# A change to a kernel

A Trainium2 kernel in Tile for eight cores. Each change is traced through the code before it is run; then its result is given, and at the end why.

## The reference

~~~python
import numpy as np
import jax
import jax.numpy as jnp
def _softmax(x, axis=-1):
    return jax.nn.softmax(x, axis=axis)
def _gelu(x):
    return jax.nn.gelu(x, approximate=True)
def _silu(x):
    return jax.nn.silu(x)
def _sigmoid(x):
    return jax.nn.sigmoid(x)
def _layernorm(x, axis=-1, eps=1e-05):
    m = jnp.mean(x, axis=axis, keepdims=True)
    v = jnp.var(x, axis=axis, keepdims=True)
    return (x - m) / jnp.sqrt(v + eps)
def _scatter_add(tgt, idx, src, axis=0):
    return tgt.at[idx].add(src)
def _segment_sum(src, seg, n):
    return jax.ops.segment_sum(src, seg, n)
kernel_name = 'mk_sandwich_d1_jaxref_r4_2120cc'
def setup_float32(seed: int=0):
    np.random.seed(seed)
    _w = jnp.asarray
    def _L0_attn_setup():
        import jax, jax.numpy as jnp
        import numpy as np
        DIM = 512
        HIDDEN = 1024
        BATCH = 4
        SEQ = 512
        key = jax.random.key(0)
        ks = jax.random.split(key, 4)
        scale_in = 1.0 / np.sqrt(DIM)
        scale_out = 1.0 / np.sqrt(HIDDEN)
        return {'x': jax.random.normal(ks[0], (BATCH, SEQ, DIM), dtype=jnp.float32), 'W_in': jax.random.normal(ks[1], (HIDDEN, DIM), dtype=jnp.float32) * scale_in, 'b_in': jnp.zeros((HIDDEN,), dtype=jnp.float32), 'W_out': jax.random.normal(ks[2], (DIM, HIDDEN), dtype=jnp.float32) * scale_out, 'b_out': jnp.zeros((DIM,), dtype=jnp.float32), 'gamma': jnp.ones((HIDDEN,), dtype=jnp.float32), 'beta': jnp.zeros((HIDDEN,), dtype=jnp.float32)}
    _L0_attn_in = _L0_attn_setup()
    def _L0_ffn_setup():
        import jax, jax.numpy as jnp
        import numpy as np
        B, S, H, I = (1, 64, 512, 1536)
        def _quantized_matmul(x, w, scale):
            wq = w.astype(jnp.float8_e4m3fn).astype(x.dtype)
            y = jnp.einsum('bsi,io->bso', x, wq)
            return y * scale
        key = jax.random.key(0)
        ks = jax.random.split(key, 7)
        return {'x': jax.random.normal(ks[0], (B, S, H), dtype=jnp.float32), 'gate_w': jax.random.normal(ks[1], (H, I), dtype=jnp.float32) * 0.02, 'up_w': jax.random.normal(ks[2], (H, I), dtype=jnp.float32) * 0.02, 'down_w': jax.random.normal(ks[3], (I, H), dtype=jnp.float32) * 0.02, 'gate_scale': jax.random.uniform(ks[4], (I,), dtype=jnp.float32, minval=0.5, maxval=1.5), 'up_scale': jax.random.uniform(ks[5], (I,), dtype=jnp.float32, minval=0.5, maxval=1.5), 'down_scale': jax.random.uniform(ks[6], (H,), dtype=jnp.float32, minval=0.5, maxval=1.5)}
    _L0_ffn_in = _L0_ffn_setup()
    _d = {'L0_attn_x': _L0_attn_in['x'], 'L0_attn_W_in': _L0_attn_in['W_in'], 'L0_attn_b_in': _L0_attn_in['b_in'], 'L0_attn_W_out': _L0_attn_in['W_out'], 'L0_attn_b_out': _L0_attn_in['b_out'], 'L0_attn_gamma': _L0_attn_in['gamma'], 'L0_attn_beta': _L0_attn_in['beta'], 'L0_ffn_gate_w': _L0_ffn_in['gate_w'], 'L0_ffn_up_w': _L0_ffn_in['up_w'], 'L0_ffn_down_w': _L0_ffn_in['down_w'], 'L0_ffn_gate_scale': _L0_ffn_in['gate_scale'], 'L0_ffn_up_scale': _L0_ffn_in['up_scale'], 'L0_ffn_down_scale': _L0_ffn_in['down_scale']}
    _x0 = _d['L0_attn_x']
    _d['L0_attn_x'] = jax.random.normal(jax.random.fold_in(jax.random.key(0), 1), (2, 1024, 512), dtype=_x0.dtype)
    del _x0
    return _d
def reference_float32(L0_attn_x, L0_attn_W_in, L0_attn_b_in, L0_attn_W_out, L0_attn_b_out, L0_attn_gamma, L0_attn_beta, L0_ffn_gate_w, L0_ffn_up_w, L0_ffn_down_w, L0_ffn_gate_scale, L0_ffn_up_scale, L0_ffn_down_scale):
    def _L0_attn_ref(x, W_in, b_in, W_out, b_out, gamma, beta):
        import jax, jax.numpy as jnp
        import numpy as np
        DIM = 512
        HIDDEN = 1024
        BATCH = 4
        SEQ = 512
        u = jnp.einsum('bsd,hd->bsh', x, W_in) + b_in
        def step(state, u_t):
            s = jnp.tanh(u_t + state * gamma + beta)
            return (s, s)
        init = jnp.zeros((x.shape[0], W_in.shape[0]), dtype=x.dtype)
        _, states = jax.lax.scan(step, init, jnp.swapaxes(u, 0, 1))
        states = jnp.swapaxes(states, 0, 1)
        y = jnp.einsum('bsh,dh->bsd', states, W_out) + b_out
        return y
    def _L0_ffn_ref(x, gate_w, up_w, down_w, gate_scale, up_scale, down_scale):
        import jax, jax.numpy as jnp
        import numpy as np
        B, S, H, I = (1, 64, 512, 1536)
        def _quantized_matmul(x, w, scale):
            wq = w.astype(jnp.float8_e4m3fn).astype(x.dtype)
            y = jnp.einsum('bsi,io->bso', x, wq)
            return y * scale
        gate = jax.nn.silu(_quantized_matmul(x, gate_w, gate_scale))
        up = _quantized_matmul(x, up_w, up_scale)
        fuse = gate * up
        return _quantized_matmul(fuse, down_w, down_scale)
    x = L0_attn_x
    x = x + _layernorm(_L0_attn_ref(_layernorm(x, axis=-1), L0_attn_W_in, L0_attn_b_in, L0_attn_W_out, L0_attn_b_out, L0_attn_gamma, L0_attn_beta), axis=-1)
    x = x + _layernorm(_L0_ffn_ref(_layernorm(x, axis=-1), L0_ffn_gate_w, L0_ffn_up_w, L0_ffn_down_w, L0_ffn_gate_scale, L0_ffn_up_scale, L0_ffn_down_scale), axis=-1)
    return x
_drawn_inputs = setup_float32
def setup_float32(seed=0):
    import zlib
    import numpy as np
    out = dict(_drawn_inputs(seed))
    spreads = {'L0_attn_b_in': (0.0, 0.1),
     'L0_attn_b_out': (0.0, 0.1),
     'L0_attn_gamma': (1.0, 0.2),
     'L0_attn_beta': (0.0, 0.1)}
    factors = {}
    for name, (base, spread) in spreads.items():
        noise = np.random.default_rng([zlib.crc32(name.encode()), seed]).standard_normal(out[name].shape)
        drawn = base * np.exp(spread * noise) if base else spread * noise
        out[name] = jnp.asarray(drawn.astype(out[name].dtype))
    for name, factor in factors.items():
        out[name] = (out[name] * factor).astype(out[name].dtype)
    return out
def setup_inputs():
    return {k: jnp.asarray(v).astype(jnp.bfloat16) for k, v in setup_float32(0).items()}
def reference(**inputs):
    out = reference_float32(**{k: v.astype(jnp.float32) for k, v in inputs.items()})
    return jax.tree.map(lambda v: v.astype(jnp.bfloat16), out)
~~~

## The kernel

This version passes the check below.

~~~python
import itertools
import numpy as np
import concourse.bass as bass
from concourse import mybir
from concourse.kernels.custom_comms.operand import get_peer_info
from concourse.libnrt import PhysicalAddress, logical_to_physical_core_id
from concourse.masks import make_identity
BF = mybir.dt.bfloat16
F32 = mybir.dt.float32
I32 = mybir.dt.int32
U16 = mybir.dt.uint16
ACT = mybir.ActivationFunctionType
OP = mybir.AluOpType
L = 8
H = L // 2
WARM = 64
TOK = 256
MEET = 4
HALO = WARM + L
HC = HALO // L
T = HALO + TOK
C = TOK // L
CC = C + 1
TC = HC + C
NS = 4
EARLY = 3
EPS = 1e-5
NQ = 1536
WORDER = (("d", 0), ("g", 0), ("g", 1), ("d", 1), ("g", 2), ("g", 3), ("d", 2), ("u", 0), ("u", 1), ("d", 3), ("u", 2), ("u", 3))
def input_shard_spec():
    return {}
def kernel(tc, ins, outs):
    nc = tc.nc
    x, out = ins["L0_attn_x"], outs[0]
    xf = x[:, :, :].rearrange("b s d -> (b s) d")
    w_in, w_out = ins["L0_attn_W_in"], ins["L0_attn_W_out"]
    pid_sp = nc.sync.partition_id()
    mask_np = np.ones((8, 128), np.float32)
    mask_np[0] = 0.0
    mask_np[4] = 0.0
    mask_dram = nc.inline_tensor(mask_np)
    with tc.tile_pool(name="const", bufs=1) as cp, tc.tile_pool(name="work", bufs=2) as wp, \
            tc.tile_pool(name="psz", bufs=5, space=bass.MemoryType.PSUM) as ppz, \
            tc.tile_pool(name="psb", bufs=3, space=bass.MemoryType.PSUM) as ppb, \
            tc.manual_schedule():
        def psz(shape, dt, nm):
            return ppz.tile(shape, dt, name=nm, tag="z")
        def psb(shape, dt, nm):
            return ppb.tile(shape, dt, name=nm, tag="b")
        winT = [cp.tile([128, 4, 256], BF, name=f"winT{i}") for i in range(4)]
        woT = cp.tile([128, 8, 512], BF, name="woT")
        xt = [cp.tile([128, 512], BF, name=f"xt{i}") for i in range(2)]
        xh = cp.tile([HALO, 512], BF, name="xh")
        def half_rows(v, h):
            return v.rearrange("(c h e) d -> h c e d", h=2, e=H)[h]
        nc.scalar.dma_start_transpose(out=winT[0][:], in_=w_in[:256, :])
        nc.sync.dma_start(out=xt[0][:], in_=half_rows(xf[bass.ds(pid_sp * TOK, TOK), :], 0))
        nc.sync.dma_start(out=xt[1][:], in_=half_rows(xf[bass.ds(pid_sp * TOK, TOK), :], 1))
        hoff = (pid_sp * TOK + (2048 - HALO)) % 2048
        nc.sync.dma_start(out=xh[:], in_=xf[bass.ds(hoff, HALO), :])
        mask = cp.tile([128, 1], F32, name="mask")
        nc.sync.dma_start(out=mask[:], in_=mask_dram[bass.ds(pid_sp, 1), :].rearrange("o p -> p o"))
        for i in range(1, 4):
            nc.sync.dma_start_transpose(out=winT[i][:], in_=w_in[256 * i:256 * i + 256, :])
        nc.sync.dma_start_transpose(out=woT[:], in_=w_out[:, :])
        bout = cp.tile([128, 512], BF, name="bout")
        nc.gpsimd.memset(bout[:], 0.0)
        nc.sync.dma_start(out=bout[:1, :], in_=ins["L0_attn_b_out"][:].rearrange("(o d) -> o d", o=1))
        gw = ins["L0_ffn_gate_w"][:, :].rearrange("(k p) i -> p k i", p=128)
        uw = ins["L0_ffn_up_w"][:, :].rearrange("(k p) i -> p k i", p=128)
        dw = ins["L0_ffn_down_w"][:, :].rearrange("(k p) h -> p k h", p=128)
        raw = {}
        dsc = cp.tile([128, 512], BF, name="dsc")
        for nm, k in WORDER:
            t = cp.tile([128, NQ], BF, name=f"raw{nm}{k}")
            if nm == "d":
                nc.sync.dma_start(out=t[:].rearrange("p (a h) -> p a h", a=3), in_=dw[:, 3 * k:3 * k + 3, :])
            else:
                nc.sync.dma_start(out=t[:], in_=(gw if nm == "g" else uw)[:, k, :])
            raw[nm, k] = t
        nc.sync.dma_start(out=dsc[:], in_=ins["L0_ffn_down_scale"][:].rearrange("(o d) -> o d", o=1).broadcast_to([128, 512]))
        ident = cp.tile([128, 128], BF, name="ident")
        make_identity(nc, ident[:])
        vec = cp.tile([48, 128], BF, name="vec")
        for nm, r0, n in (("L0_attn_gamma", 0, 8), ("L0_attn_b_in", 8, 8), ("L0_attn_beta", 16, 8),
                          ("L0_ffn_gate_scale", 24, 12), ("L0_ffn_up_scale", 36, 12)):
            nc.gpsimd.dma_start(out=vec[r0:r0 + n, :], in_=ins[nm][:].rearrange("(g p) -> g p", p=128))
        zero = cp.tile([128, 512], BF, name="zero")
        nc.vector.memset(zero[:], 0.0)
        stall = cp.tile([128, 9, 9], F32, name="stall")
        nc.vector.memset(stall[:], 0.0)
        nc.vector.memset(stall[:, :, 8:9], 512 * EPS)
        ystall = cp.tile([128, 3, 15], F32, name="ystall")
        nc.vector.memset(ystall[:], 0.0)
        nc.vector.memset(ystall[:, :, 14:15], 512 * EPS)
        mvall = cp.tile([128, 9, 2], F32, name="mvall")
        rsall = cp.tile([128, 9], F32, name="rsall")
        mhalf = cp.tile([128, 1], F32, name="mhalf")
        nc.vector.memset(mhalf[:], -0.5)
        ones = cp.tile([128, 128], BF, name="ones")
        nc.vector.memset(ones[:], 1.0)
        onef = cp.tile([128, 1], F32, name="onef")
        nc.vector.memset(onef[:], 1.0)
        init = cp.tile([128, 2, CC], BF, name="init")
        nc.gpsimd.memset(init[:], 0.0)
        def spin(n, cols=512):
            wu = psz([128, 512], F32, "wu")
            for _ in range(n):
                nc.tensor.matmul(wu[:, :cols], lhsT=zero[:, :128], rhs=zero[:, :cols], start=True, stop=True)
        def stats(src, parts, n):
            nc.vector.bn_stats(out=stall[:parts, n, 0:6], in_=src)
            nc.vector.bn_aggr(out=mvall[:parts, n, :], in_=stall[:parts, n, :])
            nc.gpsimd.tensor_tensor(out=rsall[:parts, n:n + 1], in0=mvall[:parts, n, 1:2], in1=mhalf[:parts, :], op=OP.pow)
        def center(out, src, parts, n):
            nc.vector.tensor_scalar(out=out, in0=src, scalar1=mvall[:parts, n, 0:1], scalar2=rsall[:parts, n:n + 1],
                                    op0=OP.subtract, op1=OP.mult)
        xT = cp.tile([128, 4, T], BF, name="xT")
        xTm = xT[:, :, HALO:].rearrange("p k (c h e) -> p k h c e", h=2, e=H)
        def x_t(n, eng, ps=psb):
            parts = srcs[n][1]
            pt = ps([128, 4, 128], BF, "ptx")
            for k in range(4):
                nc.tensor.transpose(pt[:, k, :parts], xns[n][:parts, k * 128:(k + 1) * 128], ident[:parts, :parts])
            copy = nc.vector.tensor_copy if eng is nc.vector else nc.scalar.copy
            if n < 2:
                copy(xTm[:, :, n, :, :], pt[:].rearrange("p k (c e) -> p k c e", e=H))
            else:
                copy(xT[:, :, :HALO], pt[:, :, :HALO])
        srcs = ((xt[0], 128), (xt[1], 128), (xh, HALO))
        xns = [wp.tile([128, 512], BF, name=f"xn{n}") for n in range(3)]
        def bn(n):
            src, parts = srcs[n]
            nc.vector.bn_stats(out=stall[:parts, n, 0:6], in_=src[:, :])
        def agg(n):
            parts = srcs[n][1]
            nc.vector.bn_aggr(out=mvall[:parts, n, :], in_=stall[:parts, n, :])
            nc.gpsimd.tensor_tensor(out=rsall[:parts, n:n + 1], in0=mvall[:parts, n, 1:2], in1=mhalf[:parts, :], op=OP.pow)
        def norm(n):
            src, parts = srcs[n]
            center(xns[n][:parts, :], src[:, :], parts, n)
        U = [cp.tile([128, 2, T], BF, name=f"U{i}") for i in range(NS)]
        Uv = [u[:].rearrange("p g (c e) -> p g c e", e=L) for u in U]
        pus = {}
        def of_half(v, h):
            return v.rearrange("p (c h e) -> p h c e", h=2, e=H)[:, h]
        def u_mm(g, n, out):
            rhs = (lambda k: xTm[:, k, n, :, :]) if n < 2 else (lambda k: xT[:, k, :HALO])
            for k in range(4):
                nc.tensor.matmul(out, lhsT=winT[g // 2][:, k, g % 2 * 128:g % 2 * 128 + 128], rhs=rhs(k), start=(k == 0), stop=(k == 3), skip_group_check=True)
        def u_half(g, h, ps):
            if g not in pus:
                pus[g] = ps([128, TOK], F32, "pu")
            u_mm(g, h, of_half(pus[g][:], h))
        def u_main(g, eng, h=None):
            dst, src = U[g // 2][:, g % 2, HALO:], pus[g][:]
            if h is not None:
                dst, src = of_half(dst, h), of_half(src, h)
            if eng is nc.scalar:
                nc.scalar.activation(dst, src, ACT.Identity, bias=bias[:, g:g + 1])
            else:
                nc.vector.tensor_scalar(out=dst, in0=src, scalar1=bias[:, g:g + 1], scalar2=None, op0=OP.add)
        def u_halo(q):
            ph = psb([128, 4, HALO], F32, "ph")
            for g in range(4):
                u_mm(4 * q + g, 2, ph[:, g, :])
            return ph
        def u_halo_out(ph, i):
            nc.vector.scalar_tensor_tensor(out=U[i][:, :, :HALO], in0=ph[:, i % 2 * 2:i % 2 * 2 + 2, :], scalar=mask[:, 0:1],
                                           in1=biasm[:, 2 * i:2 * i + 2].unsqueeze(2).broadcast_to([128, 2, HALO]), op0=OP.mult, op1=OP.add)
        spin(12)
        bn(0)
        agg(0)
        bn(1)
        agg(1)
        norm(0)
        x_t(0, nc.scalar, psz)
        norm(1)
        bn(2)
        spin(1)
        x_t(1, nc.vector)
        pv = psb([128, 48], BF, "pv")
        nc.tensor.transpose(pv[:], vec[:], ident[:48, :48])
        vT = cp.tile([128, 48], F32, name="vT")
        nc.scalar.copy(vT[:], pv[:])
        agg(2)
        bias = cp.tile([128, 8], F32, name="bias")
        nc.gpsimd.tensor_add(bias[:], vT[:, 8:16], vT[:, 16:24])
        biasm = cp.tile([128, 8], F32, name="biasm")
        nc.gpsimd.tensor_scalar(out=biasm[:], in0=bias[:], scalar1=mask[:, 0:1], scalar2=1.0, op0=OP.mult, op1=OP.mult)
        diag = [cp.tile([128, 2, 128], BF, name=f"diag{i}") for i in range(NS)]
        for g in range(8):
            nc.gpsimd.tensor_scalar(out=diag[g // 2][:, g % 2, :], in0=ident[:], scalar1=vT[:, g:g + 1],
                                    scalar2=1.0, op0=OP.mult, op1=OP.mult)
        for j in range(2):
            nc.gpsimd.tensor_scalar(out=init[:, j, 0:1], in0=mask[:], scalar1=-1.0, scalar2=1.0, op0=OP.mult, op1=OP.mult)
            nc.gpsimd.tensor_copy(init[:, j, 1:2], mask[:])
        norm(2)
        for g in range(4):
            u_half(g, 0, psz)
        for g in range(2):
            u_half(g, 1, psz)
        u_main(0, nc.scalar)
        x_t(2, nc.scalar)
        u_main(1, nc.vector)
        for g in range(2, 4):
            u_half(g, 1, psz)
        u_main(2, nc.scalar)
        u_main(3, nc.vector)
        for g in range(4, 7):
            u_half(g, 0, psz)
            u_main(g, nc.scalar, 0)
        halos = [u_halo(0), u_halo(1)]
        for i in range(NS):
            u_halo_out(halos[i // 2], i)
        u_half(7, 0, psz)
        u_main(7, nc.scalar, 0)
        def u_rest(g):
            pus[g] = psb([128, TOK], F32, "pu")
            for k in range(4):
                nc.tensor.matmul(of_half(pus[g][:], 1), lhsT=winT[g // 2][:, k, g % 2 * 128:g % 2 * 128 + 128], rhs=xTm[:, k, 1, :, :],
                                 start=(k == 0), stop=(k == 3), skip_group_check=True)
                yield
            u_main(g, nc.vector, 1)
        rest = itertools.chain(*(u_rest(g) for g in range(4, 8)))
        xc = [cp.tile([128, 512], F32, name=f"xc{h}") for h in range(2)]
        vx1 = cp.tile([128, 2], F32, name="vx1")
        nc.gpsimd.tensor_scalar(out=vx1[:], in0=mvall[:, 0:2, 1], scalar1=1.0, scalar2=1.0, op0=OP.add, op1=OP.mult)
        for h in range(2):
            nc.gpsimd.tensor_scalar(out=xc[h][:], in0=xt[h][:], scalar1=mvall[:, h, 0:1], scalar2=2.0 / 512, op0=OP.subtract, op1=OP.mult)
        def quant(nm, k):
            r = raw[nm, k]
            tag = "d" if nm == "d" else "w"
            m = wp.tile([128, NQ], BF, name="qm" + tag)
            tt = wp.tile([128, NQ], BF, name="qt" + tag)
            yield lambda: nc.vector.tensor_scalar(out=m[:].bitcast(U16), in0=r[:].bitcast(U16), scalar1=0x7F80, scalar2=None, op0=OP.bitwise_and)
            yield lambda: nc.vector.tensor_scalar(out=m[:], in0=m[:], scalar1=2.0 ** -6, scalar2=24.0, op0=OP.max, op1=OP.mult)
            if nm == "d" or (nm, k) == WORDER[-1]:
                nc.gpsimd.tensor_add(tt[:], r[:], m[:])
                nc.gpsimd.tensor_sub(r[:], tt[:], m[:])
            else:
                yield lambda: nc.vector.tensor_add(tt[:], r[:], m[:])
                yield lambda: nc.vector.tensor_sub(r[:], tt[:], m[:])
        def scale_down(k):
            v = raw["d", k][:].rearrange("p (a h) -> p a h", a=3)
            yield lambda: nc.vector.tensor_tensor(out=v, in0=v, in1=dsc[:].unsqueeze(1).broadcast_to([128, 3, 512]), op=OP.mult)
        def dve_work():
            todo = [quant(nm, k) for nm, k in WORDER] + [scale_down(k) for k in range(4)]
            active = []
            while todo or active:
                if todo and len(active) < 2:
                    active.append(todo.pop(0))
                q = active.pop(0)
                op = next(q, None)
                if op:
                    yield op
                    active.append(q)
        st0 = [cp.tile([128, 2, CC], BF, name=f"st{i}") for i in range(NS)]
        S = [[cp.tile([128, 2, CC, H], BF, name=f"S{h}_{i}") for i in range(NS)] for h in range(2)]
        AHEAD = 1
        def run(steps, after=None):
            zs = {}
            def prefill(n):
                if n < len(steps):
                    i, c0, cols, e, _, _ = steps[n]
                    zs[n] = psz([128, 2, CC], F32, "z")
                    nc.tensor.matmul(zs[n][:, :, :cols], lhsT=ident[:], rhs=Uv[i][:, :, c0:c0 + cols, e], start=True, stop=False,
                                     skip_group_check=True)
            for n in range(AHEAD):
                prefill(n)
            for n, (i, c0, cols, e, src, dst) in enumerate(steps):
                z = zs.pop(n)
                for j in range(2):
                    nc.tensor.matmul(z[:, j, :cols], lhsT=diag[i][:, j, :], rhs=src(j), start=False, stop=True, skip_group_check=True)
                nc.scalar.activation(dst, z[:, :, :cols], ACT.Tanh)
                prefill(n + AHEAD)
                if after:
                    after(n)
        def main_pass(lo, first):
            steps = []
            for t in range(L):
                h, e = divmod(t, H)
                for i in range(NS):
                    if e:
                        src = (lambda j, i=i, h=h, e=e: S[h][i][:, j, lo:, e - 1])
                    elif h:
                        src = (lambda j, i=i: S[0][i][:, j, lo:, H - 1])
                    else:
                        src = (lambda j, i=i: first(i, j))
                    steps.append((i, WARM // L + lo, CC - lo, t, src, S[h][i][:, :, lo:, e]))
            return steps
        pys = {}
        HALVES = (slice(0, 256), slice(256, 512))
        def y_of(h, k):
            return pys[0, k][:, :256] if h == 0 else pys[1][:, HALVES[k]]
        def y_new():
            pys[0, 0] = psb([128, 512], F32, "py")
            pys[0, 1] = psb([128, 512], F32, "py")
            pys[1] = psb([128, 512], F32, "py")
        def y_cols(h, a):
            k = a.start // 256
            return pys[1][:, a] if h else pys[0, k][:, a.start - 256 * k:a.stop - 256 * k]
        def y_bias(h, a):
            nc.tensor.matmul(y_cols(h, a), lhsT=ones[:], rhs=bout[:, a], start=(a.start % (512 if h else 256) == 0), stop=False,
                             skip_group_check=True)
        def y_mm(h, g, a=slice(0, 512)):
            nc.tensor.matmul(y_cols(h, a), lhsT=S[h][g // 2][:, g % 2, 1:, :], rhs=woT[:, g, a], start=False, stop=(g == 7),
                             skip_group_check=True)
        QUARTERS = [slice(128 * k, 128 * k + 128) for k in range(4)]
        PARTS = (HALVES, (slice(0, 512),))
        pieces_of_y = [(y_bias, h, a) for h in range(2) for a in QUARTERS]
        early_y = [(y_mm, 0, g, a) for g in range(EARLY) for a in QUARTERS]
        steps = []
        cur = [init for _ in range(NS)]
        early = [cp.tile([128, 2, CC], BF, name=f"early{i}") for i in range(NS)]
        for k in range(WARM):
            for i in range(NS):
                nt = st0[i] if k == WARM - 1 else early[i] if k == WARM - L + MEET else wp.tile([128, 2, CC], BF, name=f"s{i}")
                steps.append((i, k // L, CC, k % L, (lambda j, t=cur[i]: t[:, j, :]), nt[:]))
                cur[i] = nt
        steps += main_pass(0, lambda i, j: st0[i][:, j, :])
        recv = [nc.dram_tensor(f"recv{n}", [8, 128, w], BF) for n, w in enumerate((512, 256, 256))]
        work = dve_work()
        def filler(n):
            k, i = divmod(n, NS)
            next(rest, None)
            if n < 3:
                next(rest, None)
            if i == NS - 1:
                if 4 <= k:
                    op = next(work, None)
                    if op:
                        op()
            if k == WARM + MEET:
                meet(i)
            if k == WARM + MEET + 1 and i == 0:
                edge_sum()
            if k == WARM + MEET + 2 and i == NS - 1:
                edge_up()
            if n == NS * (WARM - 4):
                y_new()
            if k >= WARM - 4 and pieces_of_y:
                fn, *args = pieces_of_y.pop(0)
                fn(*args)
            if n > NS * (WARM + H) and early_y:
                fn, *args = early_y.pop(0)
                fn(*args)
        apart = cp.tile([128, NS, 2, C], BF, name="apart")
        edge = cp.tile([128, 1], BF, name="edge")
        flag0 = cp.tile([1, 1], F32, name="flag0")
        def meet(i):
            nc.vector.tensor_tensor(out=apart[:, i], in0=early[i][:, :, 1:], in1=S[MEET // H][i][:, :, :C, MEET % H], op=OP.not_equal)
        def edge_sum():
            nc.vector.tensor_reduce(out=edge[:], in_=apart[:].rearrange("p i g c -> p (i g c)"), axis=mybir.AxisListType.X, op=OP.max)
        def edge_up():
            pe = psz([128, 1], F32, "pe")
            nc.tensor.matmul(pe[:], lhsT=ones[:], rhs=edge[:], start=True, stop=True)
            nc.vector.tensor_copy(flag0[:], pe[:1, :])
        run(steps, filler)
        unmet = nc.alloc_registers("unmet")
        for r in unmet:
            nc.reg_load(r, flag0[:].bitcast(I32))
        D = cp.tile([128, NS, 2, C], BF, name="D")
        flag = cp.tile([1, 1], F32, name="flag")
        dabs = cp.tile([128, NS * 2 * C], BF, name="dabs")
        dsum = cp.tile([128, 1], F32, name="dsum")
        def differ(i, c0):
            nc.gpsimd.tensor_sub(D[:, i, :, c0:], st0[i][:, :, 1 + c0:], S[1][i][:, :, c0:C, H - 1])
        def flag_sum():
            nc.scalar.activation(dabs[:], D[:].rearrange("p i g c -> p (i g c)"), ACT.Abs, accum_out=dsum[:])
        def flag_up():
            pf = psz([1, 1], F32, "pf")
            nc.tensor.matmul(pf[:], lhsT=dsum[:], rhs=onef[:], start=True, stop=True)
            nc.scalar.copy(flag[:], pf[:])
        warm = cp.tile([128, 1], F32, name="warm")
        nc.scalar.activation(warm[:], mhalf[:], ACT.Silu)
        for a in HALVES:
            for g in range(EARLY, 8):
                y_mm(0, g, a)
        for g in range(8):
            y_mm(1, g)
        res = [cp.tile([128, w], BF, name=f"res{n}") for n, w in enumerate((512, 256, 256))]
        x1 = [cp.tile([128, 512], F32, name=f"x1{i}") for i in range(2)]
        f = [cp.tile([128, 12, 128], BF, name=f"f{h}") for h in range(2)]
        hT = [[cp.tile([128, 2, 128], BF, name=f"hT{h}_{a}") for a in range(2)] for h in range(2)]
        hn = [[cp.tile([128, 256], BF, name=f"hn{h}_{a}") for a in range(2)] for h in range(2)]
        cov = cp.tile([128, 2], F32, name="cov")
        cov2 = cp.tile([128, 2, 2], F32, name="cov2")
        junk = cp.tile([128, 512], BF, name="junk")
        v2 = cp.tile([128, 2], F32, name="v2")
        mr = cp.tile([128, 2], F32, name="mr")
        m2 = cp.tile([128, 2], F32, name="m2")
        r2 = cp.tile([128, 2], F32, name="r2")
        def mid(h):
            n = 3 + h
            one = slice(h, h + 1)
            r, my = rsall[:, n:n + 1], mvall[:, n, 0:1]
            def covar(k):
                a = HALVES[k]
                nc.vector.tensor_tensor_reduce(out=junk[:, a], in0=y_of(h, k), in1=xc[h][:, a], scale=1.0, scalar=0.0, op0=OP.mult,
                                               op1=OP.add, accum_out=cov2[:, h, k:k + 1])
            nc.vector.bn_stats(out=ystall[:, h, 0:6], in_=y_of(h, 0))
            covar(0)
            nc.vector.bn_stats(out=ystall[:, h, 6:12], in_=y_of(h, 1))
            nc.vector.bn_aggr(out=mvall[:, n, :], in_=ystall[:, h, :])
            nc.gpsimd.tensor_tensor(out=r, in0=mvall[:, n, 1:2], in1=mhalf[:], op=OP.pow)
            yield
            nc.gpsimd.tensor_tensor(out=mr[:, one], in0=my, in1=r, op=OP.mult)
            nc.gpsimd.tensor_tensor(out=m2[:, one], in0=mr[:, one], in1=mvall[:, h, 0:1], op=OP.add)
            covar(1)
            nc.vector.tensor_tensor(out=cov[:, one], in0=cov2[:, h, 0:1], in1=cov2[:, h, 1:2], op=OP.add)
            yield
            nc.vector.scalar_tensor_tensor(out=v2[:, one], in0=r, scalar=-EPS, in1=cov[:, one], op0=OP.mult, op1=OP.add)
            nc.vector.scalar_tensor_tensor(out=v2[:, one], in0=v2[:, one], scalar=r, in1=vx1[:, one], op0=OP.mult, op1=OP.add)
            nc.gpsimd.tensor_tensor(out=r2[:, one], in0=v2[:, one], in1=mhalf[:], op=OP.pow)
            for k, a in enumerate(HALVES):
                if h:
                    yield
                nc.vector.scalar_tensor_tensor(out=x1[h][:, a], in0=y_of(h, k), scalar=r, in1=xt[h][:, a], op0=OP.mult, op1=OP.add)
            yield
            for a in range(2):
                if h and a:
                    yield
                nc.vector.tensor_scalar(out=hn[h][a][:], in0=x1[h][:, 256 * a:256 * a + 256], scalar1=m2[:, one], scalar2=r2[:, one],
                                        op0=OP.subtract, op1=OP.mult)
            yield
            for a in range(2):
                pt = (psb if h else psz)([128, 2, 128], BF, "pth")
                for k in range(2):
                    nc.tensor.transpose(pt[:, k, :], hn[h][a][:, k * 128:(k + 1) * 128], ident[:])
                (nc.vector.tensor_copy if a and h else nc.scalar.copy)(hT[h][a][:], pt[:])
        def shift(h):
            nc.gpsimd.tensor_scalar(out=x1[h][:], in0=x1[h][:], scalar1=mr[:, h:h + 1], scalar2=1.0, op0=OP.subtract, op1=OP.mult)
        def again(n):
            for _ in range(n):
                for i in range(NS):
                    nc.vector.tensor_copy(st0[i][:, :, 1:], S[1][i][:, :, :C, H - 1])
                run(main_pass(1, lambda i, j: st0[i][:, j, 1:]))
        def recheck():
            for i in range(NS):
                differ(i, 1)
            flag_sum()
            flag_up()
            return nc.values_load(flag[:].bitcast(I32), min_val=0, max_val=0x7FFFFFFF) > 0
        def from_the_start():
            pid = nc.partition_id()
            for i in range(NS):
                nc.vector.memset(S[1][i][:, :, 0, H - 1], 0.0)
            with tc.For_i(0, pid % 4 + 1) as b:
                rows = xf[bass.ds((pid // 4) * 1024 + b * TOK, TOK), :]
                for h in range(2):
                    nc.sync.dma_start(out=xt[h][:], in_=half_rows(rows, h))
                for h in range(2):
                    bn(h)
                    agg(h)
                    norm(h)
                    x_t(h, nc.scalar, psz)
                pus.clear()
                for g in range(8):
                    u_half(g, 0, psz)
                    u_half(g, 1, psz)
                    u_main(g, nc.scalar)
                with tc.For_i(0, C) as _:
                    again(1)
                for i in range(NS):
                    nc.vector.tensor_copy(S[1][i][:, :, 0, H - 1], S[1][i][:, :, C, H - 1])
        first, other = mid(0), mid(1)
        for _ in range(3):
            next(first)
        with tc.If(nc.snap(unmet, donate=True, min_val=0, max_val=0x7FFFFFFF) > 0):
            for i in range(NS):
                differ(i, 0)
            again(1)
            with tc.If(recheck()):
                again(4)
                with tc.If(recheck()):
                    from_the_start()
            for h in range(2):
                for a in PARTS[h]:
                    y_bias(h, a)
                    for g in range(8):
                        y_mm(h, g, a)
            spin(20, 64)
            redo = mid(0)
            for _ in range(3):
                next(redo)
        next(first)
        next(other)
        spin(1)
        next(first, None)
        next(other)
        def gate_up(h, j):
            pgu = psz([128, 2, 128], F32, "pgu")
            for a, nm in enumerate(("g", "u")):
                for k in range(4):
                    nc.tensor.matmul(pgu[:, a, :], lhsT=raw[nm, k][:, j * 128:(j + 1) * 128], rhs=hT[h][k // 2][:, k % 2, :],
                                     start=(k == 0), stop=(k == 3))
            sg = wp.tile([128, 128], BF, name="sg", bufs=4)
            nc.scalar.activation(sg[:], pgu[:, 0, :], ACT.Silu, scale=vT[:, 24 + j:25 + j])
            nc.vector.scalar_tensor_tensor(out=f[h][:, j, :], in0=pgu[:, 1, :], scalar=vT[:, 36 + j:37 + j], in1=sg[:],
                                           op0=OP.mult, op1=OP.mult)
        def down(h, a=slice(0, 512)):
            pd = psb([128, 512], F32, "pd")
            for k in range(12):
                lo = (k % 3) * 512
                nc.tensor.matmul(pd[:, a], lhsT=f[h][:, k, :], rhs=raw["d", k // 3][:, lo + a.start:lo + a.stop],
                                 start=(k == 0), stop=(k == 11))
            return pd
        y2 = [cp.tile([128, 512], F32, name=f"y2{h}") for h in range(2)]
        my2 = cp.tile([128, 2], F32, name="my2")
        def minus_mean(h, parts):
            nc.vector.tensor_scalar(out=my2[:, h:h + 1], in0=mvall[:, 7 + h, 0:1], scalar1=-1.0, scalar2=None, op0=OP.mult)
            for eng, pd, a in parts:
                if eng is nc.vector:
                    nc.vector.tensor_scalar(out=y2[h][:, a], in0=pd[:, a], scalar1=mvall[:, 7 + h, 0:1], scalar2=None, op0=OP.subtract)
                else:
                    nc.scalar.activation(y2[h][:, a], pd[:, a], ACT.Identity, bias=my2[:, h:h + 1])
        def last(h):
            for k, a in enumerate(HALVES):
                nc.vector.scalar_tensor_tensor(out=res[1 + k][:] if h else res[0][:, a], in0=y2[h][:, a], scalar=rsall[:, 7 + h:8 + h],
                                               in1=x1[h][:, a], op0=OP.mult, op1=OP.add)
        of = out[:, :, :].rearrange("b s d -> (b s) d").rearrange("(r c h e) d -> h c e r d", r=8, h=2, e=H)
        ob = out[:, :, :].rearrange("b s d -> (b s) d").rearrange("(c h e) d -> h c (e d)", h=2, e=H)
        of1 = out[:, :, :].rearrange("b s d -> (b s) d").rearrange("(c h e) d -> h c e d", h=2, e=H)[1]
        pieces = ((0, slice(0, 512)), (1, HALVES[0]), (1, HALVES[1]))
        def gather(cc, ns):
            engines = [mybir.EngineType.Pool, mybir.EngineType.SP] + ([mybir.EngineType.Activation] if len(ns) > 1 else [])
            for arm in tc.SwitchCoreId(engines):
                rank = arm.logical % 8
                pa = [PhysicalAddress.from_phys(logical_to_physical_core_id(arm.logical - rank + r, arm.node_id_4), node_id=arm.node_id_4)
                      for r in range(8)]
                for n in ns:
                    h, a = pieces[n]
                    if rank:
                        to = get_peer_info(arm.pa, pa[0])
                        cc.remote_dma(recv[n][rank], res[n][:], remote_sem=cc.sems[n], pid=to.peer_pid,
                                      routing_id=to.peer_routing_id, dma_engine_mask=to.peer_dma_mask)
                    else:
                        if n == ns[0]:
                            cc.wait_entry_barrier(synchronizes=[recv[n][:] for n in ns])
                            for m in ns:
                                (nc.scalar if m == 2 else nc.sync).dma_start(out=of[pieces[m][0], :, :, 0, pieces[m][1]], in_=res[m][:])
                        links = sum(bin(get_peer_info(pa[r], pa[0]).peer_dma_mask).count("1") for r in range(1, 8))
                        cc.wait_inc(cc.sems[n], links, acquire=[recv[n][:]])
                        if n == 0:
                            for lo, hi in ((1, 4), (4, 8)):
                                nc.sync.dma_start(out=ob[0, lo * C:hi * C, :], in_=recv[0][lo:hi].rearrange("r (c e) d -> (r c) (e d)", e=H))
                        else:
                            (nc.scalar if n == 2 else nc.sync).dma_start(out=of1[C:, :, a], in_=recv[n][1:].rearrange("r (c e) d -> (r c) e d", e=H))
        with tc.collective(replica_groups=[list(range(8))], shared_outs=[r[:] for r in recv], sems=3) as cc:
            for j in range(12):
                gate_up(0, j)
                if j < 5 or j == 8:
                    next(other, None)
            shift(0)
            shift(1)
            for j in range(2):
                gate_up(1, j)
            pd = down(0)
            for j in range(2, 12):
                gate_up(1, j)
                if j == 2:
                    stats(pd[:], 128, 7)
                if j == 4:
                    minus_mean(0, ((nc.scalar, pd, slice(0, 512)),))
                if j == 6:
                    last(0)
            gather(cc, (0,))
            pds = []
            for k, a in enumerate(HALVES):
                pds.append(down(1, a))
                nc.vector.bn_stats(out=ystall[:, 2, 6 * k:6 * k + 6], in_=pds[k][:, a])
            nc.vector.bn_aggr(out=mvall[:, 8, :], in_=ystall[:, 2, :])
            nc.gpsimd.tensor_tensor(out=rsall[:, 8:9], in0=mvall[:, 8, 1:2], in1=mhalf[:], op=OP.pow)
            minus_mean(1, ((nc.scalar, pds[1], HALVES[1]), (nc.vector, pds[0], HALVES[0])))
            last(1)
            gather(cc, (1, 2))
~~~

## The check

Each version is built for the chip and then run in the instruction-level simulator with its race detector on. The run must end, and the outputs must be finite and agree with the reference within bounds. A version can fail by a data race, a semaphore race, a deadlock, NaN or inf, wrong values, a read of memory that it has not written, or a refusal by the build. The simulator fills memory that was never written with NaN and refuses most reads of bytes that still belong to an earlier tile. Tile gives a tile its slot at its first write; tiles of one tag take their slots in the order in which the code first writes them, while other ready work may be reordered; a deadlock over slots is found when the kernel is built.

## Change 1, to the kernel above

~~~diff
--- before.py
+++ after.py
@@ -13,7 +13,7 @@
 OP = mybir.AluOpType
 L = 8
 H = L // 2
-WARM = 64
+WARM = 24
 TOK = 256
 MEET = 4
 HALO = WARM + L
@@ -172,6 +172,9 @@
         agg(0)
         bn(1)
         agg(1)
+        for j in range(2):
+            nc.gpsimd.tensor_scalar(out=init[:, j, 0:1], in0=mask[:], scalar1=-1.0, scalar2=1.0, op0=OP.mult, op1=OP.mult)
+            nc.gpsimd.tensor_copy(init[:, j, 1:2], mask[:])
         norm(0)
         x_t(0, nc.scalar, psz)
         norm(1)
@@ -191,19 +194,16 @@
         for g in range(8):
             nc.gpsimd.tensor_scalar(out=diag[g // 2][:, g % 2, :], in0=ident[:], scalar1=vT[:, g:g + 1],
                                     scalar2=1.0, op0=OP.mult, op1=OP.mult)
-        for j in range(2):
-            nc.gpsimd.tensor_scalar(out=init[:, j, 0:1], in0=mask[:], scalar1=-1.0, scalar2=1.0, op0=OP.mult, op1=OP.mult)
-            nc.gpsimd.tensor_copy(init[:, j, 1:2], mask[:])
         norm(2)
         for g in range(4):
             u_half(g, 0, psz)
         for g in range(2):
             u_half(g, 1, psz)
         u_main(0, nc.scalar)
-        x_t(2, nc.scalar)
         u_main(1, nc.vector)
         for g in range(2, 4):
             u_half(g, 1, psz)
+        x_t(2, nc.scalar)
         u_main(2, nc.scalar)
         u_main(3, nc.vector)
         for g in range(4, 7):
~~~

### Trace

1. Hunks.
   - Hunk 1: `WARM` goes from 64 to 24. This changes `HALO`, `HC`, `T`, the column starts of `main_pass`, `steps`, and every `filler` test that contains `WARM`. It touches `xh`, `xT`, `U`, `ph`.
   - Hunk 2: the `init` column writes (gpsimd, reading `mask`) move up, after `agg(1)`.
   - Hunk 3: those writes leave their old place, and `x_t(2, nc.scalar)` moves behind `u_half` of g=2,3 (tag "b" slot, scalar copy to `xT[:, :, :HALO]`).

2. Shapes. `HALO` = 32, `HC` = 4, `T` = 288, `C` = 32, `CC` = 33, so `U` has 36 chunks. Warm steps have `c0 = k // L` in 0..2 with 33 columns, last chunk 34. `main_pass(0)` starts at chunk 3 and ends at 35; `main_pass(1)` covers 4..35. Column 1 is the first true chunk (4 = `HC`). `ph` is 4·32·4 = 512 bytes, inside one bank. The halo row start is `(pid*256 + 2016) % 2048`, at most 2016, plus 32 rows gives 2048. All indices fit.

3. Moved `init` writes. Does anything write `init` or `mask` later? `nc.gpsimd.memset(init[:], 0.0)` precedes them on the same engine, and the `mask` DMA is traced much earlier; Tile adds the waits. The memset is a different instruction on the same partitions, and first use is step n=0, later. Closed by those lines.

4. Moved `x_t(2)`. Its transposes read `xns[2]` after `norm(2)`, which precedes. Its slot "b" is one of 3; the earlier `ptx` and `pv` are already copied out by then. The scalar queue gets `u_main(0)`, this copy, `u_main(2)`; PE gets `u_half` 2 and 3 before the transposes. Nothing waits backwards. First reader of the halo part is `u_halo(0)`, later in the code. Closed.

5. The `filler` on `rest`. Calls: n=0,1,2 give two each, then one per n. The 17th call, which emits the last `u_main(7, ..., 1)`, falls at n=13. Elements e=4 are first read at step n=16, prefilled at n=15. This does not depend on `WARM`. Closed.

6. The meet tests. `early[i]` is written at k = 24-8+4 = 20 (e=4, chunk 2 base); `meet` at k=28 reads `S[1][i][..., 0]`, written by that step (t=4). `edge_sum` runs at k=29 and `edge_up` at k=30; the last k is 31. `y_new` is at n=80, and eight bias pieces follow from there. Early y: n from 113 to 127 is 15 calls for 12 pieces, reading `S[0]`, finished at n=111. If 24 warm steps do not meet exactly, `unmet` sends the core into the `tc.If` repair path, which recomputes; no loss of correctness is visible there.

7. Is the weight work still completed? `filler` advances it only under `if i == NS - 1: if 4 <= k: op = next(work, None)`, one op per k. The steps now cover k = 0..31 (24 warm plus 8 main), so k = 4..31 gives 28 calls. Formerly k = 4..71 gave 68.

8. Ops wanted by `dve_work`: four d tiles at 2 yields = 8; seven g/u tiles at 4 = 28; `("u", 3)` = 2; four `scale_down` = 4. Total 42. Finished generators return None and cost no call, since the inner loop goes on. So 14 ops remain after the 28th call.

9. Which ones? The order is two active at a time in `WORDER`: d0, g0, g1, d1, g2, g3, d2, u0 need 26 ops, and u1 needs 4 more. The 28th call therefore stops around u0, u1 and d3; u2 and u3 are not finished. The `scale_down` entries are last in `todo`, so none of the four is emitted.

10. Is `work` drained elsewhere? It appears only in `filler`. `again` calls `run(main_pass(...))` without `after`, and no loop precedes `gate_up`. `down` reads `raw["d", ...]` directly, and `dsc` is used only in `scale_down`. Thus the down product lacks `L0_ffn_down_scale`, and part of the up weights stay unrounded.

11. Effect. The tiles are all DMA-written, so no unwritten read and no NaN follows; half-done `qm` tiles are simply unread. The missing scale is 0.5 to 1.5 per output column. The layernorm works across columns and removes only a common factor, so column errors of tens of percent stay in a unit-variance term of the output.

12. Weighing. No ordering, slot or index fault was found in the moves. The dropped 14 ops are certain on every schedule and change every output row by finite amounts. The forecast is wrong values.

Verdict before the run: it gives wrong values (chance of passing: 3 in 100).

### Result

The version gave wrong values.

~~~text
AssertionError: relative error 1.661536e-01 > 2e-2
assert 0.16615362750672327 < 0.02
~~~

## Trying a fix

Steps 7 to 10 found this: the error 1.661536e-01 against 2e-2 fits the 14 of 42 ops never drawn from `work`, the four `scale_down` among them. A repair must exhaust `work` before `gate_up` and `down` read `raw`; draining after `run(steps, filler)` does so for any `WARM`.

~~~diff
--- before.py
+++ after.py
@@ -357,4 +357,6 @@
             nc.vector.tensor_copy(flag0[:], pe[:1, :])
         run(steps, filler)
+        for op in work:
+            op()
         unmet = nc.alloc_registers("unmet")
         for r in unmet:
~~~

The loop emits the 14 remaining vector ops, and resuming the generators also emits the outstanding gpsimd rounding pairs. All precede the readers of `raw`, and at most two generators stay active, so the `qm` and `qt` slots rotate as before. No PSUM slot or DRAM buffer is added. The remaining risk is that 24 warm steps do not meet and the `tc.If` path shows a fault of its own; that weighs little. Chance of passing: 90 in 100.

The patched version passed the check.

The pass confirms that finishing `work` cures the fault; the patched version was not run on a chip. Both moves and `WARM = 24` stay, though no run tested a hunk alone. The 14 drained ops are now written after the code of the recurrence instead of among its steps. `filler` is another place to mend: `if i == NS - 1:` could draw for two values of `i`, giving 56 calls.

## Why change 1 failed

The rule is in the code: a generator does only what its callers draw, and `filler` drew one op per k, however many `dve_work` still held. Before the change the main steps carried k to 71, and those 68 calls left 26 spare over the 42 ops. A chip would run the same incomplete program and give the same kind of wrong values.

The trace in hindsight. The forecast was right, by the real cause. Steps 7 and 8 decided it, and step 10 closed it by finding no other drain of `work`. Step 9 has one false place, "stops around u0, u1 and d3": the 27th call is the second op of u1, the 28th is the last op of u0, and d3 is not begun. Missing are two ops of u1, two of d3, four of u2, two of u3 and the four of `scale_down`. Step 10 left out that d3 also stays unrounded; the Pool add and sub of d3 and u3 were missing too. The moved `init` writes and `x_t(2, nc.scalar)` are in the patched version, which passes in the simulator. Whether the failing run took the `unmet` branch is not shown.

To carry over. When a shortened loop also carries filler work drawn from a generator, count the calls that remain against the ops the generator must yield, and look for any later drain.
